# A change to a kernel

A Trainium2 kernel in raw Bass. Each change is traced through the code before it is run; then its result is given, and at the end why.

## The inputs

From the reference program:

~~~python
kernel_name = 'mk_seq_preln_d1_jaxref_r8_7d34bc'
_drawn_inputs = setup_inputs
def setup_inputs(seed: int=0):
    np.random.seed(seed)
    _w = jnp.asarray
    def _L0_attn_setup():
        import jax, jax.numpy as jnp
        import numpy as np
        key = jax.random.key(seed)
        k1, k2, k3 = jax.random.split(key, 3)
        N, S, D = (8, 256, 128)
        x = jax.random.normal(k1, (N, S, D), dtype=jnp.float32)
        std = np.sqrt(2.0 / D).astype(np.float32)
        w_lhs = jax.random.normal(k2, (1, 1, D), dtype=jnp.float32) * std
        w_rhs = jax.random.normal(k3, (1, 1, D), dtype=jnp.float32) * std
        return {'x': x, 'w_lhs': w_lhs, 'w_rhs': w_rhs}
    _L0_attn_in = _L0_attn_setup()
    def _L0_ffn_setup():
        import math
        import jax, jax.numpy as jnp
        import numpy as np
        TOP_K = 2
        _GELU_C = math.sqrt(2.0 / math.pi)
        def gelu_new(x):
            return 0.5 * x * (1.0 + jnp.tanh(_GELU_C * (x + 0.044715 * x * x * x)))
        key = jax.random.key(seed)
        ks = jax.random.split(key, 6)
        B, T, C, E, H = (2, 256, 128, 8, 512)
        s_in = 1.0 / math.sqrt(C)
        s_hid = 1.0 / math.sqrt(H)
        return {'x': jax.random.normal(ks[0], (B, T, C), dtype=jnp.float32), 'router_w': jax.random.normal(ks[1], (E, C), dtype=jnp.float32) * s_in, 'w_fc': jax.random.normal(ks[2], (E, C, H), dtype=jnp.float32) * s_in, 'b_fc': jax.random.normal(ks[3], (E, H), dtype=jnp.float32) * 0.02, 'w_proj': jax.random.normal(ks[4], (E, H, C), dtype=jnp.float32) * s_hid, 'b_proj': jax.random.normal(ks[5], (E, C), dtype=jnp.float32) * 0.02}
    _L0_ffn_in = _L0_ffn_setup()
    _d = {'L0_attn_x': _L0_attn_in['x'], 'L0_attn_w_lhs': _L0_attn_in['w_lhs'], 'L0_attn_w_rhs': _L0_attn_in['w_rhs'], 'L0_ffn_router_w': _L0_ffn_in['router_w'], 'L0_ffn_w_fc': _L0_ffn_in['w_fc'], 'L0_ffn_b_fc': _L0_ffn_in['b_fc'], 'L0_ffn_w_proj': _L0_ffn_in['w_proj'], 'L0_ffn_b_proj': _L0_ffn_in['b_proj']}
    _x0 = _d['L0_attn_x']
    _d['L0_attn_x'] = jax.random.normal(jax.random.fold_in(jax.random.key(seed), 1), (4, 1024, 128), dtype=_x0.dtype)
    del _x0
    return _d
def setup_inputs(seed=0):
    import zlib
    import numpy as np
    out = dict(_drawn_inputs(seed))
    spreads = {}
    factors = {'L0_ffn_b_fc': 6.116, 'L0_ffn_b_proj': 4.093}
    for name, (base, spread) in spreads.items():
        noise = np.random.default_rng([zlib.crc32(name.encode()), seed]).standard_normal(out[name].shape)
        drawn = base * np.exp(spread * noise) if base else spread * noise
        out[name] = jnp.asarray(drawn.astype(out[name].dtype))
    for name, factor in factors.items():
        out[name] = (out[name] * factor).astype(out[name].dtype)
    return out
~~~

## The kernel

This version passes the check below. Parts that the changes do not touch are left out, as marked.

~~~python
import math
from contextlib import ExitStack
import concourse.bass as bass
from concourse import mybir
P = 128
F32 = mybir.dt.float32
F32R = mybir.dt.float32r
F16 = mybir.dt.float16
U32 = mybir.dt.uint32
I32 = mybir.dt.int32
ALU = mybir.AluOpType
ACT = mybir.ActivationFunctionType
AX_X = mybir.AxisListType.X
RMAX = bass.bass_isa.ReduceOp.max
EPS = 1e-5
TOP = 2.0 ** 14
TO_WHOLE = 1.5 * 2.0 ** 23
def preln_attention_moe(nc, x, w_lhs, w_rhs, router_wT, w_fc, b_fc, w_proj, b_proj, out):
    NT = x.shape[1]
    D = x.shape[2]
    E = router_wT.shape[1]
    HID = w_fc.shape[2]
    HC = HID // P
    B = 4
    BT = NT // B
    S = BT * P
    N = NT * P
    K = 2
    ROW = D + 4
    NUMBER, FIRST_EXPERT, GATES = D, D + 1, D + 2
    H = 2
    W = H * P
    NB = 8
    FULL = 3 * NB
    NTILES = FULL + (K * N + E * (P - 1)) // P - H * FULL
    TURNS = -(-NTILES // NB)
    NTABLE = TURNS * NB
    for n in (2, 3, 4):
        assert (K * n * S - E * (W - 1)) // W >= (n - 1) * NB
    GROUPS = [slice(0, NB), slice(NB, 2 * NB), slice(2 * NB, FULL), slice(FULL, NTABLE)]
    ORDER = list(range(2 * NB))
# ... lines 42 to 48 left out
    EARLY = FULL - 1 + 2 * E
    assert K * S == W * E
    UE = B
    assert (K * 2 * S + E * (W - 1)) // W < FULL and E <= NB and H == 2
    NH = 4
    NR = 2 * NB
    slots = nc.dram_tensor("slots", [E * N, ROW], F32, kind="Internal").ap()
    SPARE = K * N + E * W
    results = nc.dram_tensor("results", [SPARE + NTABLE * W, D], F32, kind="Internal").ap()
    assert D == P and NT % (B * 8) == 0 and E == 8
    with ExitStack() as ctx:
        def sb(name, shape, dt):
            return ctx.enter_context(nc.sbuf_tensor(name, shape, dt))
        def sem(name):
            return ctx.enter_context(nc.semaphore(name))
        TU = BT // 2
        UNITS = 2 * B
        HALF = TU * P
        AUG = D + 1 + E
        RING = 12
        assert HALF == 512 and TU == 4
        ROUNDS = [(b * BT + half * TU, b * BT + half * TU + TU) if b == B - 2 else (b * BT, (b + 1) * BT)
                  for b in range(B) for half in range(2 if b == B - 2 else 1)]
        ROUNDS_BY = [sum(stop <= (b + 1) * BT for _, stop in ROUNDS) for b in range(B)]
# ... lines 73 to 93 left out
        moments = sb("moments", [P, 2, TU, 2], F32)
        var_eps = sb("var_eps", [P, 4, TU], F32)
        neg_mean = sb("neg_mean", [P, 2, TU], F32)
# ... lines 97 to 101 left out
        moments2 = sb("moments2", [P, 2, TU, 2], F32)
        var2 = sb("var2", [P, 2, TU], F32)
        neg_mean2 = sb("neg_mean2", [P, 2, TU], F32)
# ... lines 105 to 143 left out
        before = sb("before", [P, P], F16)
        ones16 = sb("ones16", [P, P], F16)
        stage = sb("stage", [P, 2, BT, ROW], F32)
        empty = raw_fc[:, 0:E * H * ROW].rearrange("p (e h r) -> p e h r", e=E, h=H)
        region = sb("region", [P, E], F32)
# ... lines 149 to 178 left out
        xs = [xs_all[:, a, :, :] for a in range(NB)]
        xT = h_all[:, 0:NH * W].bitcast(F16).rearrange("p (a n) -> p a n", a=NH)
        biased = h_all[:, NH * W:2 * NH * W].rearrange("p (a h d) -> p a h d", a=NH, h=H)
        hid = raw_fc[:, :].rearrange("p (a c n) -> p a c n", a=NH, c=HC)
# ... lines 183 to 188 left out
        bank = [ctx.enter_context(nc.psum_tensor(f"bank{i}", [P, 512], F32)) for i in range(2)]
        sc_ps = ctx.enter_context(nc.psum_tensor("sc_ps", [P, 4, 512], F32))
        av_ps = ctx.enter_context(nc.psum_tensor("av_ps", [P, 2, 512], F32))
        att = av_ps[:, :, :].rearrange("p a (t c) -> p (a t) c", t=2)
        def halves(r):
            start, stop = ROUNDS[r]
            return slice(start % BT // TU, (start % BT + stop - start) // TU)
        def within(r):
            start, stop = ROUNDS[r]
            return slice(start % BT, start % BT + stop - start)
        def rank_at(r):
            start, stop = ROUNDS[r]
            n = (stop - start) // TU * (TU + 1) * E
            return bank[1][:, 0:n] if r + 1 < len(ROUNDS) else av_ps[:, 0, 256:256 + n]
        x0_in = sem("x0_in")
        x_in = [sem(f"x_in{i}") for i in range(B)]
        rw_in = sem("rw_in")
# ... lines 206 to 213 left out
        stats_made = sem("stats_made")
        moments_made = sem("moments_made")
        var_made = sem("var_made")
        spread_made = sem("spread_made")
        mean_turned = sem("mean_turned")
        rstd_made = sem("rstd_made")
        shift_made = sem("shift_made")
        h_made = sem("h_made")
        second_h_made = sem("second_h_made")
# ... lines 223 to 251 left out
        ln2_stats = sem("ln2_stats")
        ln2_moments = sem("ln2_moments")
        ln2_var = sem("ln2_var")
        ln2_mean = sem("ln2_mean")
        ln2_rstd = sem("ln2_rstd")
        ln2_shift = sem("ln2_shift")
        h2_made = sem("h2_made")
        h2hi_made = sem("h2hi_made")
# ... lines 260 to 296 left out
        N_CONSTS = 24 + len(GROUPS) + len(ends)
        FIRST = [(r, c) for r in range(TU) for c in range(2)]
        SECOND = [(4, 0), (5, 0), (4, 1), (6, 0), (5, 1), (7, 0), (6, 1), (7, 1)]
        BLOCKS = FIRST + SECOND
        MAXES = len(FIRST) + len(SECOND)
        EXPS = 2 * BT
        def kept(r):
            return sc_ps[:, r % TU, :]
        def block_bank(n):
            r, c = BLOCKS[n]
            if n < len(FIRST):
                return kept(r) if c == 0 else bank[r % 2][:, :]
            return bank[(r + 1) % 2][:, :] if c == 0 else kept(r)
        def exp_source(n):
            if n < BT:
                return bank[(n // 2 + 1) % 2][:, :] if n % 2 else kept(n // 2)
            return kept(n - BT) if n < BT + TU else again[:, n - BT - TU, :]
        def exp_rows(n):
            if n < BT:
                return (n // 2, TU + n // 2)[n % 2]
            return (n - TU, n - BT - TU)[n >= BT + TU]
        SCORED_WITH = {9: 2, 11: 4, 13: 6}
        SCORED = [n for n in range(MAXES) if n not in SCORED_WITH]
        SHIFTS = BT + TU
        GROUP = 4
        def route_bank(b):
            return av_ps[:, 0, :] if b == 0 else bank[1][:, :]
        def normalised(u, t):
            if u >= 2:
                return h_made, 2 + TU * (u - 2) + t + 1
            if t >= 2:
                return second_h_made, 2 * u + t - 1
            return (h_made, third_h_made)[u], t + 1
        def scored_at(b, n):
            return len(SCORED) * b + SCORED.index(n) + 1
        def shifted_at(b, n):
            return SHIFTS * b + n + 1
        def attended_at(m):
            return m // GROUP + 1
        def maxed_at(b, n):
            return MAXES * b + n + 1
        def exp_at(b, n):
            return EXPS * b + n + 1
        def second_turn(u):
            return sc_ps[:, TU - 1 - u, :]
        def token_tile(u, t):
            return u * TU + t
        PIECES = BT
        def piece(i):
            return raw_fc[:, i * HID:(i + 1) * HID], wfc_hi[:, i, :], wfc_lo[:, i, :]
        def over(ap, n):
            return ap.unsqueeze(1).to_broadcast([P, n, E])
        def per(ap, n):
            return ap.unsqueeze(2).to_broadcast([P, n, E])
# ... lines 351 to 497 left out
        def halves_of(k):
            return H if ORDER[k] < FULL else 1
        def returned_by(k):
            return 16 * sum(halves_of(j) for j in range(k % NR, k, NR))
        def run_each_tile(load_experts, step, lag, between):
            opened = set()
            for k in range(NTILES):
                turn = ORDER[k] // NB
                if turn not in opened:
                    if 0 < turn < len(GROUPS):
                        between(turn)
                    load_experts(turn)
                    opened.add(turn)
                step(k, k % NB)
            for k in range(NTILES, NTILES + lag):
                step(k, k % NB)
        DIGIT = E.bit_length() - 1
        def no_experts(turn):
            pass
        def expert_loader(engine, digits):
            def load_experts(turn):
                if turn not in digits:
                    digits[turn] = engine.value_load(turn_experts[0:1, turn:turn + 1], min_val=0, max_val=E ** NB - 1)
            return load_experts
        def expert_of(digits, k):
            turn, place = divmod(ORDER[k], NB)
            return (digits[turn] >> (DIGIT * place)) & (E - 1)
# ... lines 525 to 533 left out
        def up_ps(k, c):
            w = halves_of(k) * P
            return sc_ps[:, (up_bank[k] + c * w // 512) % 4, c * w % 512:c * w % 512 + w]
        def tile_there(k):
            return 0 <= k < NTILES
        def up_at(k):
            return k + 1
        def turned_at(k):
            return max(k - 1, 1 if k < 2 else 2)
        def pair(u):
            if u < UE:
                return (hT_hi, hT_lo)[u // 2][:, u % 2, :].bitcast(F32)
            return (raw_fc, raw_proj)[u // 2 - 2][:, u % 2 * TU * K * D:(u % 2 + 1) * TU * K * D]
        assert S == TU * K * D
        LATE = NTILES - 5
        def down_done(k):
            return (late_down, k - LATE + 1) if k >= LATE else (stepped, k + 4)
        @block.sync
        def _(sp):
            sp.dma_start(res[:, 0:TU, :], x[:, 0:TU, :]).then_inc(x0_in, 16)
            sp.dma_start(res[:, TU:BT, :], x[:, TU:BT, :]).then_inc(x_in[0], 16)
            sp.dma_start(w_d[:, 0:1], w_lhs).then_inc(w_in, 16)
            sp.dma_start(w_d[:, 1:2], w_rhs).then_inc(w_in, 16)
            sp.dma_start(rwT[:, :], router_wT).then_inc(rw_in, 16)
            for b in range(1, B):
                sp.dma_start(res[:, b * BT:(b + 1) * BT, :], x[:, b * BT:(b + 1) * BT, :]).then_inc(x_in[b], 16)
            sp.dma_start(bfc[:, :, :], b_fc).then_inc(small_in, 16)
            sp.dma_start(bpr[:, :, :], b_proj.unsqueeze(0).to_broadcast([P, E, D])).then_inc(small_in, 16)
            sp.dma_start(raw_fc[:, :], w_fc.rearrange("c e h -> c (e h)")).then_inc(wfc_in, 16)
            sp.dma_start(raw_proj[:, :], w_proj.rearrange("p e c d -> p (e c d)")).then_inc(wpr_in, 16)
            sp.wait_ge(emptied, 32)
            for a in range(2):
                sp.wait_ge(dispatched[a], 16 * K * BT)
            sp.wait_ge(table_made, 1)
            def more_dispatched(group):
                if group < 3:
                    sp.wait_ge(dispatched[group - 1], 16 * K * 2 * BT)
                sp.wait_ge(table_made, group + 1)
            def load(k, a):
                rows = halves_of(k) * P
                start = sp.value_load(tile_start[0:1, ORDER[k]:ORDER[k] + 1], min_val=0, max_val=E * N - rows)
                if k >= NB:
                    sp.wait_ge(stepped, turned_at(k - NB))
                    sp.wait_ge(row_made, k - NB + 1)
                sp.dma_start(xs[a][:, 0:halves_of(k), :],
                             slots[bass.ds(start, rows), :].rearrange("(p h) r -> p h r", h=halves_of(k))).then_inc(xs_in[a], 16)
            run_each_tile(no_experts, load, 0, more_dispatched)
            both = results[0:K * N, :].rearrange("(p t k) d -> p t (k d)", p=P, k=K)
            for first, stop, done in ((0, UE, EARLY), (UE, 2 * B, NTILES)):
                for a in range(NR):
                    sp.wait_ge(returned[a], 16 * sum(halves_of(k) for k in range(a, done, NR)))
                for u in range(first, stop):
                    sp.dma_start(pair(u), both[:, u * TU:(u + 1) * TU, :].rearrange("p t x -> p (t x)")).then_inc(results_in[u], 16)
            for u in range(UE, 2 * B):
                sp.wait_ge(added, u + 1)
                sp.dma_start(out[:, u * TU:(u + 1) * TU, :], res[:, u * TU:(u + 1) * TU, :]).then_inc(stored, 16)
            sp.wait_ge(stored, 16 * 2 * B)
        @block.gpsimd
        def _(pool):
            for m in (ident, ident16):
                pool.memset(m[:, :], 0.0).then_inc(consts, 1)
            pool.memset(minus_half[:, :], -0.5).then_inc(consts, 1)
            pool.memset(euler[:, :], math.e).then_inc(consts, 1)
            pool.iota(expert_id[:, :, :], pattern=[[0, BT], [1, E]], base=0, channel_multiplier=0,
                      allow_small_or_imprecise_dtypes=True).then_inc(consts, 1)
            pool.iota(lane[:, :], pattern=[[1, 2 * E]], base=0, channel_multiplier=0,
                      allow_small_or_imprecise_dtypes=True).then_inc(consts, 1)
            pool.iota(region[:, :], pattern=[[N, E]], base=0, channel_multiplier=0,
                      allow_small_or_imprecise_dtypes=True).then_inc(consts, 1)
            pool.iota(next_slot[:, :], pattern=[[N, E]], base=0, channel_multiplier=0,
                      allow_small_or_imprecise_dtypes=True).then_inc(consts, 1)
            pool.iota(row_id[:, :], pattern=[[K, NT]], base=0, channel_multiplier=K * NT,
                      allow_small_or_imprecise_dtypes=True).then_inc(consts, 1)
            for of in GROUPS:
                pool.iota(tile_id[:, of], pattern=[[1, of.stop - of.start]], base=0, channel_multiplier=0,
                          allow_small_or_imprecise_dtypes=True).then_inc(consts, 1)
                pool.iota(tile_at[:, of], pattern=[[P if of.start == FULL else W, of.stop - of.start]], base=0, channel_multiplier=0,
                          allow_small_or_imprecise_dtypes=True).then_inc(consts, 1)
            for zeros in ends:
                pool.memset(zeros[:, 0:E], 0.0).then_inc(consts, 1)
            for a in range(NB):
                ins = pool.memset(digit[:, a:a + 1], float(E ** a))
            ins.then_inc(consts, 1)
            pool.iota(place[:, :], pattern=[[1, H]], base=0, channel_multiplier=H,
                      allow_small_or_imprecise_dtypes=True).then_inc(consts, 1)
            pool.iota(small_place[:, :], pattern=[[0, 1]], base=0, channel_multiplier=1,
                      allow_small_or_imprecise_dtypes=True).then_inc(consts, 1)
            pool.iota(spare[:, :, :], pattern=[[W, NTABLE], [1, H]], base=SPARE, channel_multiplier=H,
                      allow_small_or_imprecise_dtypes=True).then_inc(consts, 1)
            pool.memset(taken[:, :, TU:TU + 1, :], 0.0).then_inc(consts, 1)
            pool.memset(ones16[:, :], 1.0).then_inc(consts, 1)
            pool.memset(ones_r[:, :].bitcast(F32), 1.0).then_inc(consts, 1)
            pool.memset(neg_cols[:, :, :], 0.0).then_inc(consts, 1)
            pool.memset(h_aug[:, :, :, D:D + 1], 1.0).then_inc(consts, 1)
            def scale(u):
                pool.wait_ge(moments_made, u + 1)
                if u >= 2:
                    pool.wait_ge(shift_made, u - 1)
                pool.tensor_scalar(neg_mean[:, u % 2, :], moments[:, u % 2, :, 0], -1.0, 1.0, ALU.mult, ALU.mult).then_inc(mean_turned, 1)
                pool.wait_ge(var_made, u + 1)
                if u >= 2:
                    if u < 4:
                        pool.wait_ge(*normalised(u - 2, 1))
                    pool.wait_ge(*normalised(u - 2, TU - 1))
                    pool.wait_ge(spread_made, u - 1)
                pool.tensor_tensor(rstd[:, u % 2, :], var_eps[:, u % 4, :], minus_half[:, 0:TU], ALU.pow).then_inc(rstd_made, 1)
                pool.wait_ge(rstd_made, u + 1)
                pool.wait_ge(mean_turned, u + 1)
                pool.tensor_tensor(shift[:, u % 2, :], neg_mean[:, u % 2, :], rstd[:, u % 2, :], ALU.mult).then_inc(shift_made, 1)
            def scale_ln2(u):
                mine = rstd2[:, (u // 2) % 2, (u % 2) * TU:(u % 2 + 1) * TU]
                pool.wait_ge(ln2_moments, u + 1)
                pool.tensor_scalar(neg_mean2[:, u % 2, :], moments2[:, u % 2, :, 0], -1.0, 1.0, ALU.mult, ALU.mult).then_inc(ln2_mean, 1)
                pool.wait_ge(ln2_var, u + 1)
                if u >= 2:
                    pool.wait_ge(h2hi_made, u - 1)
                if u >= 4:
                    pool.wait_ge(gap_made, u // 2 - 1)
                pool.tensor_tensor(mine, var2[:, u % 2, :], minus_half[:, 0:TU], ALU.pow).then_inc(ln2_rstd, 1)
                pool.wait_ge(ln2_rstd, u + 1)
                pool.wait_ge(ln2_mean, u + 1)
                pool.tensor_tensor(shift2[:, u % 2, :], neg_mean2[:, u % 2, :], mine, ALU.mult).then_inc(ln2_shift, 1)
            def low_part(i):
                raw, hi, lo = piece(i)
                pool.wait_ge(w_scaled, i + 1)
                pool.tensor_tensor(lo, raw, hi, ALU.subtract).then_inc(w_split, 1)
            def beside_sums(u):
                pool.wait_ge(inv_made, u + 1)
            EMPTY_PIECES = -(-E * H * ROW // HID)
            assert EMPTY_PIECES + 3 == PIECES
            def clear_empty():
                pool.wait_ge(w_split, EMPTY_PIECES)
                pool.memset(empty, 0.0).then_inc(empty_made, 1)
                pool.wait_ge(empty_made, 1)
                pool.iota(empty[:, :, :, NUMBER], pattern=[[W, E], [1, H]], base=K * N, channel_multiplier=H,
                          allow_small_or_imprecise_dtypes=True).then_inc(empty_made, 1)
            def store_empty(half):
                pool.wait_ge(empty_made, 2)
                first = slots.rearrange("(e n) r -> e n r", e=E)[:, 0:W, :].rearrange("e (p h) r -> p e (h r)", h=H)
                of = slice(half * E // 2, (half + 1) * E // 2)
                pool.dma_start(first[:, of, :], empty[:, of, :, :].rearrange("p e h r -> p e (h r)")).then_inc(emptied, 16)
            def dispatch(b, i):
                t, k = divmod(i, K)
                n = b * BT + t
                pool.wait_ge(h2lo_made, n // TU + 1)
                pool.wait_ge(meta_made, next(r for r, (_, stop) in enumerate(ROUNDS) if n < stop) + 1)
                if n == 0:
                    pool.wait_ge(emptied, 32)
                pool.indirect_dma_start(out=slots[:, :], out_offset=bass.IndirectOffsetOnAxis(ap=slot[:, n, k:k + 1], axis=0),
                                        in_=stage[:, b % 2, t, :], in_offset=None).then_inc(dispatched[b % 2], 16)
            def gate_powers(r):
                mine = within(r)
                pool.wait_ge(gap_made, r + 1)
                if r >= 1:
                    pool.wait_ge(slots_made, 4 * r)
                pool.tensor_tensor(gate2[:, mine], euler[:, mine], gap[:, mine], ALU.pow).then_inc(gate_exp, 1)
            PACE_OWN = (11, 12, 13, 14, 15)
            PACE_MAX = (0, 2, 4)
            PACE_NEXT = (0, 1, 2, 3, 4, 5, 6, 7)
            SCATTERS = K * BT
            assert len(PACE_OWN) + len(PACE_MAX) + len(PACE_NEXT) == SCATTERS
            def dispatch_own(b, part):
                for i, n in enumerate(PACE_OWN):
                    if (i >= 2) != part:
                        continue
                    pool.wait_ge(exp_made, exp_at(b + 1, n))
                    dispatch(b, i)
            def dispatch_max(b):
                for i, n in enumerate(PACE_MAX):
                    pool.wait_ge(max_made, maxed_at(b + 2, n))
                    dispatch(b, len(PACE_OWN) + i)
            def dispatch_next(b, part):
                for i, n in enumerate(PACE_NEXT):
                    if i // 4 == part:
                        pool.wait_ge(exp_made, exp_at(b + 2, n))
                        dispatch(b, len(PACE_OWN) + len(PACE_MAX) + i)
# ... lines 710 to 713 left out
            scale(1)
            pool.wait_ge(shift_made, 2)
            for t in range(2):
                pool.tensor_scalar(h_aug[:, 0, TU + t, 0:D], res[:, token_tile(1, t), :], rstd[:, 1, t:t + 1], shift[:, 1, t:t + 1],
# ... lines 718 to 779 left out
            LAST_SCATTERS = {4: range(0, 8), 5: range(8, SCATTERS)}
            def give_back(k, a):
                pool.wait_ge(row_made, k + 1)
                pool.wait_ge(gated_made, k + 1)
                for h in range(halves_of(k)):
                    pool.indirect_dma_start(out=results[:, :], out_offset=bass.IndirectOffsetOnAxis(ap=result_row[a][:, h:h + 1], axis=0),
                                            in_=gated[a][h], in_offset=None).then_inc(returned[a], 16)
            def step(k, a):
                for i in LAST_SCATTERS.get(k, ()):
                    dispatch(B - 1, i)
                if k >= 4:
                    if k < NTILES - 6:
                        pool.wait_ge(stepped, up_at(k))
                    give_back(k - 4, (k - 4) % NR)
            run_each_tile(no_experts, step, 4, lambda group: None)
        @block.scalar
        def _(act):
            def normalise(u, t):
                act.wait_ge(shift_made, u + 1)
                b = u // 2
                if b >= 2:
                    act.wait_ge(av_done, attended_at(EXPS * (b - 1) - 1))
                act.activation(h_aug[:, b % 2, (u % 2) * TU + t, 0:D], res[:, token_tile(u, t), :], ACT.Identity,
                               bias=shift[:, u % 2, t:t + 1], scale=rstd[:, u % 2, t:t + 1]).then_inc(h_made, 1)
            def high_parts(u):
                act.wait_ge(h_turned, u + 1)
                b = u // 2
                cols = slice((u % 2) * HALF, (u % 2 + 1) * HALF)
                src = bank[u % 2 if u < 2 else 0][:, :]
                act.activation(hT_hi[:, b % 2, cols], src, ACT.Copy).then_inc(hThi_made, 1)
                act.activation(q_hi[:, b % 2, cols], src, ACT.Copy, scale=w_d[:, 2:3]).then_inc(qhi_made, 1)
            def keep_rows(u):
                act.wait_ge(neg_turned, u + 1)
                act.activation(neg_rows[:, :], bank[0][:, :], ACT.Copy).then_inc(rows_made, 1)
            def keep_again(b, r):
                act.wait_ge(max_made, maxed_at(b, 2 * r + 1))
                act.activation(again[:, r, :], block_bank(2 * r + 1), ACT.Copy).then_inc(again_kept, 1)
            def exponent(b, n):
                m = EXPS * b + n
                if n < SHIFTS:
                    act.wait_ge(shifted, shifted_at(b, n))
                else:
                    act.wait_ge(again_shifted, TU * b + n - SHIFTS + 1)
                if m >= RING:
                    act.wait_ge(av_done, attended_at(m - RING))
                act.activation(probT[:, m % RING, :], exp_source(n), ACT.Exp).then_inc(exp_made, 1)
            def make_h2(u, t):
                act.wait_ge(ln2_shift, u + 1)
                b = u // 2
                n = token_tile(u, t)
                if u >= 2:
                    act.wait_ge(h2lo_made, u - 1)
                scale = rstd2[:, b % 2, (u % 2) * TU + t:(u % 2) * TU + t + 1]
                bias = shift2[:, u % 2, t:t + 1]
                act.activation(h2[:, u % 2, t, :], res[:, n, :], ACT.Identity, bias=bias, scale=scale).then_inc(h2_made, 1)
            def high_h2(u):
                act.wait_ge(h2_made, TU * (u + 1))
                b = u // 2
                if b >= 2:
                    act.wait_ge(dispatched[b % 2], 16 * K * BT * (b // 2))
                high = stage[:, b % 2, (u % 2) * TU:(u % 2 + 1) * TU, :].bitcast(F16)[:, :, 0:D]
                act.activation(high, h2[:, u % 2, :, :], ACT.Copy).then_inc(h2hi_made, 1)
            def split_weights(i):
                raw, hi, lo = piece(i)
                if i == 0:
                    act.wait_ge(scales_made, 1)
                act.activation(hi, raw, ACT.Copy, scale=scale_up[:, 0:1])
                act.activation(raw, raw, ACT.Copy, scale=scale_up[:, 0:1]).then_inc(w_scaled, 1)
# ... lines 848 to 907 left out
            def copy_xT(k, a):
                if k < 3:
                    act.wait_ge(first_turned, k + 1)
                else:
                    act.wait_ge(stepped, turned_at(k))
                n = 2 * halves_of(k) * P
                act.activation(xT[:, a % NH, 0:n], bank[a % 2][:, :].bitcast(F16)[:, 0:n], ACT.Copy).then_inc(xT_made, 1)
            def gelu(k, a):
                e = expert_of(digits, k)
                act.wait_ge(stepped, up_at(k))
                if k >= NH:
                    act.wait_ge(*down_done(k - NH))
                for c in range(HC):
                    ins = act.activation(hid[:, a % NH, c, 0:halves_of(k) * P], up_ps(k, c), ACT.Gelu_apprx_tanh,
                                         bias=bfc[:, e, c:c + 1], scale=scale_down[:, 0:1])
                ins.then_inc(gelu_done, 1)
# ... lines 924 to 950 left out
        def _(pe):
            def stay_busy(n):
                for _ in range(n):
                    pe.matmul(av_ps[:, 1, :], busy[:, 0:P], busy[:, :], start=True, stop=True, skip_group_check=True)
            pe.wait_ge(busy_made, 1)
            stay_busy(16)
            pe.wait_ge(consts, N_CONSTS - 2)
            pe.wait_ge(ident_made, 1)
            def turn_h(u):
                b = u // 2
                o = bank[u % 2 if u < 2 else 0]
                for t in range(TU):
                    pe.wait_ge(*normalised(u, t))
                    mm = pe.transpose(o[:, t * P:(t + 1) * P], h_aug[:, b % 2, (u % 2) * TU + t, 0:D], ident[:, :])
                mm.then_inc(h_turned, 1)
                if u < 2:
                    for t in range(TU):
                        mm = pe.transpose(second_turn(u)[:, t * P:(t + 1) * P], h_aug[:, 0, u * TU + t, 0:D], ident[:, :])
                    mm.then_inc(h_turned_again, 1)
            def parts_made(u):
                pe.wait_ge(hThi_made, u + 1)
                pe.wait_ge(qhi_made, u + 1)
                pe.wait_ge(hTlo_made, u + 1)
                pe.wait_ge(qlo_made, u + 1)
            def score(b, n):
                r, c = BLOCKS[n]
                rows = slice(r * P, (r + 1) * P)
                cols = slice(c * HALF, (c + 1) * HALF)
                a = b % 2
# ... lines 980 to 984 left out
                if first and n == 1:
                    pe.wait_ge(qlo_made, 1)
                pe.matmul(o, q_hi[:, a, rows], hT_hi[:, a, cols], start=True, stop=False, skip_group_check=True)
                if first:
                    pe.wait_ge(hTlo_made, c + 1)
                pe.matmul(o, q_hi[:, a, rows], hT_lo[:, a, cols], start=False, stop=False, skip_group_check=True)
                if first:
                    pe.wait_ge(qlo_made, 1)
                mm = pe.matmul(o, q_lo[:, a, rows], hT_hi[:, a, cols], start=False, stop=True, skip_group_check=True)
                if n in SCORED:
                    mm.then_inc(scored, 1)
            def turn_negs(u):
                pe.wait_ge(negs_made, u + 1)
                for t in range(TU):
                    mm = pe.transpose(bank[0][:, t * P:(t + 1) * P], neg_cols[:, t, :], ident[:, :])
                mm.then_inc(neg_turned, 1)
            def shift_scores(n):
                pe.matmul(exp_source(n), ones_r[:, :], neg_rows[:, :], start=False, stop=True, skip_group_check=True).then_inc(shifted, 1)
            def spread_rows():
                pe.matmul(bank[1][:, :], ones_r[:, :], neg_rows[:, :], start=True, stop=True, skip_group_check=True).then_inc(rows_spread, 1)
            def attend(b, n, parts=range(TU)):
                m = EXPS * b + n
                if 0 in parts:
                    pe.wait_ge(exp_made, m + 1)
                for t in parts:
                    mm = pe.matmul(att[:, t, 0:AUG], probT[:, m % RING, t * P:(t + 1) * P], h_aug[:, b % 2, exp_rows(n), :],
                                   start=(n % BT == 0 and t % 2 == 0), stop=(n % BT == BT - 1), skip_group_check=True)
                if m % GROUP == GROUP - 1 and TU - 1 in parts:
                    mm.then_inc(av_done, 1)
            def route(b, tiles=range(BT)):
                if 0 in tiles:
                    pe.wait_ge(rwlo_made, 1)
                for t in tiles:
                    rows = slice(t * P, (t + 1) * P)
                    o = route_bank(b)[:, 2 * t * E:2 * (t + 1) * E]
                    pe.matmul(o, hT_hi[:, b % 2, rows], rw_parts[:, :], start=True, stop=False, skip_group_check=True)
                    mm = pe.matmul(o[:, 0:E], hT_lo[:, b % 2, rows], rw_hi, start=False, stop=True, skip_group_check=True)
                if BT - 1 in tiles:
                    mm.then_inc(hrw_made, 1)
            def rank_round(r):
# ... lines 1025 to 1029 left out
                n = rank_ps.shape[1] // E
                mm = pe.matmul(rank_ps, before[:, :], mine.rearrange("p a t e -> p (a t e)"), start=True, stop=False,
                               skip_group_check=True)
                for i in range(n):
                    half, t = divmod(i, TU + 1)
                    if t < TU:
                        later_tiles = rank_ps[:, (i + 1) * E:n * E].rearrange("p (t e) -> p t e", e=E)
                        mm = pe.matmul(later_tiles, ones16[:, :], mine[:, half, t:t + 1, :].to_broadcast([P, n - 1 - i, E]), start=False,
                                       stop=(i == n - 2), skip_group_check=True)
                mm.then_inc(ranked, 1)
            turn_h(0)
# ... lines 1041 to 1157 left out
            def turn_slots(k, a):
                pe.wait_ge(xs_in[a], 16 * (k // NB + 1))
                if k >= 2:
                    pe.wait_ge(xT_made, k - 1)
                o = bank[a % 2][:, :].bitcast(F16)
                w = halves_of(k) * P
                for part in range(2):
                    for h in range(halves_of(k)):
                        x = xs[a][:, h, :].bitcast(F16)[:, part * D:(part + 1) * D]
                        mm = pe.transpose(o[:, part * w + h * P:part * w + (h + 1) * P], x, ident16[:, :])
                if k < 3:
                    mm.then_inc(first_turned, 1)
            def up(k, a):
# ... lines 1171 to 1175 left out
                for c in range(HC):
                    o = up_ps(k, c)
                    of = slice(c * P, (c + 1) * P)
                    pe.matmul(o, wfc_hi[:, e, of], xT[:, a % NH, 0:w], start=True, stop=False, skip_group_check=True)
                    pe.matmul(o, wfc_hi[:, e, of], xT[:, a % NH, w:2 * w], start=False, stop=False, skip_group_check=True)
                    mm = pe.matmul(o, wfc_lo[:, e, of], xT[:, a % NH, 0:w], start=False, stop=True, skip_group_check=True)
                mm.then_inc(stepped, 1)
            def down(k, a):
# ... lines 1184 to 1192 left out
                for h in range(halves_of(k)):
                    rows = slice(h * P, (h + 1) * P)
                    o = av_ps[:, a % 2, h * D:(h + 1) * D]
                    for c in range(HC):
                        mm = pe.matmul(o, hid[:, a % NH, c, rows], wpr[:, e, c, :], start=(c == 0 and h == 0), stop=(c == HC - 1), skip_group_check=True)
                if k >= LATE:
                    mm.then_inc(late_down, 1)
            def step(k, a):
                if tile_there(k + 2):
                    turn_slots(k + 2, (a + 2) % NB)
                if 0 < k < NTILES:
                    up(k, a)
                if k >= 2:
                    down(k - 2, (a - 2) % NB)
                if k == 3:
                    pe.wait_ge(biased_made, 1)
                    rank_round(len(ROUNDS) - 1)
# ... lines 1210 to 1220 left out
            run_each_tile(load_experts, step, 2, lambda group: pe.wait_ge(table_made, group + 1))
        @block.vector
        def _(dve):
            def take_stats(u):
                if u < 2:
                    dve.wait_ge((x0_in, x_in[0])[u], 16)
                else:
                    dve.wait_ge(x_in[u // 2], 16)
                for t in range(TU):
                    ins = dve.bn_stats(stats[:, u % 2, t, :], res[:, token_tile(u, t), :])
                ins.then_inc(stats_made, 1)
                dve.wait_ge(stats_made, u + 1)
                if u >= 2:
                    dve.wait_ge(mean_turned, u - 1)
                for t in range(TU):
                    ins = dve.bn_aggr(moments[:, u % 2, t, :], stats[:, u % 2, t, :])
                ins.then_inc(moments_made, 1)
                dve.wait_ge(moments_made, u + 1)
                if u >= 4:
                    dve.wait_ge(rstd_made, u - 3)
                dve.tensor_scalar(var_eps[:, u % 4, :], moments[:, u % 2, :, 1], EPS, None, ALU.add).then_inc(var_made, 1)
            def take_spread(u):
                dve.wait_ge(var_made, u + 1)
                dve.wait_ge(rstd_made, u + 1)
                at = slice((u % 2) * TU, (u % 2 + 1) * TU)
                dve.tensor_tensor(spread[:, (u // 2) % 2, at], var_eps[:, u % 4, :], rstd[:, u % 2, :], ALU.mult).then_inc(spread_made, 1)
            def low_hT(u):
                dve.wait_ge(hThi_made, u + 1)
                b = u // 2
                cols = slice((u % 2) * HALF, (u % 2 + 1) * HALF)
                src = second_turn(u) if u < 2 else bank[0][:, :]
                if u < 2:
                    dve.wait_ge(h_turned_again, u + 1)
                else:
                    dve.wait_ge(qhi_made, u + 1)
                dve.tensor_tensor(hT_lo[:, b % 2, cols], src, hT_hi[:, b % 2, cols].bitcast(F32), ALU.subtract).then_inc(hTlo_made, 1)
            def low_q(u):
                dve.wait_ge(qhi_made, u + 1)
                b = u // 2
                cols = slice((u % 2) * HALF, (u % 2 + 1) * HALF)
                src = second_turn(u) if u < 2 else bank[0][:, :]
                dve.scalar_tensor_tensor(out=q_lo[:, b % 2, cols], in0=src, scalar=w_d[:, 2:3], in1=q_hi[:, b % 2, cols].bitcast(F32),
                                         op0=ALU.mult, op1=ALU.subtract).then_inc(qlo_made, 1)
            def low_parts(u):
                low_hT(u)
                low_q(u)
            def keep_hrw(b):
                dve.wait_ge(hrw_made, b + 1)
                o = route_bank(b)[:, 0:2 * BT * E].rearrange("p (t j e) -> p t e j", j=2, e=E)
                dve.tensor_reduce(h_aug[:, b % 2, :, D + 1:AUG], o, AX_X, ALU.add).then_inc(hrw_kept, 1)
                dve.wait_ge(hrw_kept, b + 1)
                dve.wait_ge(spread_made, 2 * b + 2)
                if b >= 2:
                    dve.wait_ge(lg_made, 2 * b - 2)
                dve.tensor_tensor(x_logits[:, b % 2, :, :], h_aug[:, b % 2, :, D + 1:AUG], bc(spread[:, b % 2, :], BT), ALU.mult).then_inc(xlogits_made, 1)
            chain = [0]
            def link(ins):
                chain[0] += 1
                ins.then_inc(dve_chain, 1)
                dve.wait_ge(dve_chain, chain[0])
            def find_peaks(i):
                if i == 0:
                    dve.wait_ge(wfc_in, 16)
                dve.tensor_reduce(piece_peak[:, i:i + 1], piece(i)[0], AX_X, ALU.max,
                                  apply_absolute_value=True).then_inc(piece_peaks, 1)
            def join_peaks():
                dve.wait_ge(piece_peaks, PIECES)
                dve.tensor_reduce(peak[:, :], piece_peak[:, :], AX_X, ALU.max).then_inc(peak_made, 1)
            def find_scales():
                dve.wait_ge(peaks_made, 1)
                link(dve.tensor_scalar(peaks[:, :], peaks[:, :], 2.0 ** -90, 2.0 ** 100, ALU.max, ALU.min))
                link(dve.tensor_scalar(pow2[:, :].bitcast(U32), peaks[:, :].bitcast(U32), 0x7F800000, None, ALU.bitwise_and))
                link(dve.reciprocal(scale_up[:, :], pow2[:, :]))
                link(dve.tensor_scalar(scale_up[:, :], scale_up[:, :], TOP, None, ALU.mult))
                dve.sem_inc(scales_made, 1)
                link(dve.tensor_scalar(scale_down[:, :], pow2[:, :], 1.0 / TOP, None, ALU.mult))
            def row_max(b, n):
                r, c = BLOCKS[n]
                if n in SCORED_WITH:
                    dve.wait_ge(shifted, shifted_at(b, SCORED_WITH[n]))
                else:
                    dve.wait_ge(scored, scored_at(b, n))
                dve.tensor_reduce(neg_piece[:, r // TU, r % TU, c:c + 1], block_bank(n), AX_X, ALU.max, negate=True).then_inc(max_made, 1)
            def shift_again(b, r):
                dve.wait_ge(rows_spread, b + 1)
                dve.wait_ge(again_kept, TU * b + r + 1)
                dve.tensor_tensor(again[:, r, :], again[:, r, :], bank[1][:, :], ALU.add).then_inc(again_shifted, 1)
            def join_max(u):
                b, half = divmod(u, 2)
                dve.wait_ge(max_made, maxed_at(b, (7, 15)[half]))
                dve.tensor_reduce(neg_max[:, half, :], neg_piece[:, half, :, :], AX_X, ALU.min).then_inc(neg_chain, 1)
                dve.wait_ge(neg_chain, 2 * u + 1)
                if u >= 1:
                    dve.wait_ge(neg_turned, u)
                dve.tensor_copy(neg_cols[:, :, 0].bitcast(F32R), neg_max[:, half, :]).then_inc(neg_chain, 1)
                dve.wait_ge(neg_chain, 2 * u + 2)
                dve.tensor_tensor(neg_cols[:, :, 1], neg_max[:, half, :], neg_cols[:, :, 0], ALU.subtract).then_inc(negs_made, 1)
            def bc(ap, n=BT):
                return ap.unsqueeze(2).to_broadcast([P, n, E])
            def add_attention(u):
                b, half = divmod(u, 2)
                dve.wait_ge(av_done, attended_at(EXPS * b + (7, 15)[half]))
                dve.reciprocal(inv_sum[:, half, :], att[:, :, D]).then_inc(inv_made, 1)
                dve.wait_ge(inv_made, u + 1)
                for t in range(TU):
                    n = token_tile(u, t)
                    ins = dve.scalar_tensor_tensor(out=res[:, n, :], in0=att[:, t, 0:D], scalar=inv_sum[:, half, t:t + 1],
                                                   in1=res[:, n, :], op0=ALU.mult, op1=ALU.add)
                ins.then_inc(res_made, 1)
                dve.tensor_tensor(lg_part[:, :, :], att[:, :, D + 1:AUG], bc(inv_sum[:, half, :], TU), ALU.mult).then_inc(lgpart_made, 1)
            def add_logits(u):
                b, half = divmod(u, 2)
                dve.wait_ge(lgpart_made, u + 1)
                dve.wait_ge(xlogits_made, b + 1)
                at = slice(half * TU, (half + 1) * TU)
                dve.tensor_tensor(lg[:, at, :], lg_part[:, :, :], x_logits[:, b % 2, at, :], ALU.add).then_inc(lg_made, 1)
            def nothing():
                pass
            def take_stats2(u, between=nothing):
                dve.wait_ge(res_made, u + 1)
                for t in range(TU):
                    between()
                    ins = dve.bn_stats(stats2[:, u % 2, t, :], res[:, token_tile(u, t), :])
                ins.then_inc(ln2_stats, 1)
            def take_moments2(u, between=nothing):
                between()
                dve.wait_ge(ln2_stats, u + 1)
                if u >= 2:
                    dve.wait_ge(ln2_mean, u - 1)
                for t in range(TU):
                    ins = dve.bn_aggr(moments2[:, u % 2, t, :], stats2[:, u % 2, t, :])
                ins.then_inc(ln2_moments, 1)
                between()
                dve.wait_ge(ln2_moments, u + 1)
                if u >= 2:
                    dve.wait_ge(ln2_rstd, u - 1)
                dve.tensor_scalar(var2[:, u % 2, :], moments2[:, u % 2, :, 1], EPS, None, ALU.add).then_inc(ln2_var, 1)
            def ln2_steps(u):
                dve.wait_ge(res_made, u + 1)
                for t in range(TU):
                    ins = dve.bn_stats(stats2[:, u % 2, t, :], res[:, token_tile(u, t), :])
                    if t == TU - 1:
                        ins.then_inc(ln2_stats, 1)
                    yield
                take_moments2(u)
            def split_h2(u):
                b = u // 2
                dve.wait_ge(h2hi_made, u + 1)
                part = stage[:, b % 2, (u % 2) * TU:(u % 2 + 1) * TU, :].bitcast(F16)
                dve.tensor_tensor(part[:, :, D:2 * D], h2[:, u % 2, :, :], part[:, :, 0:D], ALU.subtract).then_inc(h2lo_made, 1)
            done = [0]
            def route_link(ins):
                done[0] += 1
                ins.then_inc(route_chain, 1)
            def route_settle():
                dve.wait_ge(route_chain, done[0])
            def note(ins):
                chain[0] += 1
                ins.then_inc(dve_chain, 1)
            def settle():
                dve.wait_ge(dve_chain, chain[0])
# ... lines 1382 to 1413 left out
            def find_gap(r):
                mine = within(r)
                b = ROUNDS[r][0] // BT
                route_link(dve.tensor_tensor(step_down[:, mine], best[:, mine, 1], best[:, mine, 0], ALU.subtract))
                route_settle()
                dve.wait_ge(ln2_rstd, ROUNDS[r][1] // TU)
                if r >= 1:
                    dve.wait_ge(gate_exp, r)
                dve.tensor_tensor(gap[:, mine], step_down[:, mine], rstd2[:, b % 2, mine], ALU.mult).then_inc(gap_made, 1)
            def keep_ranks(r):
                rank_ps = rank_at(r)
                n = rank_ps.shape[1]
                mine = within(r)
                found = rank_ps.rearrange("p (a t e) -> p a t e", t=TU + 1, e=E)[:, :, 0:TU, :]
                dve.wait_ge(ranked, r + 1)
                dve.tensor_tensor(rank[:, mine, :].rearrange("p (a t) e -> p a t e", t=TU), found,
                                  next_slot[:, :].unsqueeze(1).unsqueeze(1).to_broadcast([P, n // ((TU + 1) * E), TU, E]), ALU.add).then_inc(ranks_made, 1)
                dve.wait_ge(ranks_made, r + 1)
                dve.tensor_tensor(next_slot[:, :], next_slot[:, :], rank_ps[:, n - E:n], ALU.add).then_inc(ranks_kept, 1)
            def find_slots(r, between=nothing):
                at, mine = slice(*ROUNDS[r]), within(r)
                b = ROUNDS[r][0] // BT
                rows = stage[:, b % 2, mine, :]
                for k in range(K):
                    route_link(dve.tensor_tensor(pick[k][:, mine, :], pick[k][:, mine, :], rank[:, mine, :], ALU.mult))
# ... lines 1439 to 1450 left out
                if b >= 2:
                    dve.wait_ge(dispatched[b % 2], 16 * K * BT * (b // 2))
                dve.reciprocal(rows[:, :, GATES], gate_sum[:, mine]).then_inc(slots_made, 1)
                between()
                dve.wait_ge(slots_made, 4 * r + 3)
                dve.tensor_tensor(rows[:, :, GATES + 1], rows[:, :, GATES], gate2[:, mine], ALU.mult).then_inc(slots_made, 1)
                between()
                dve.wait_ge(slots_made, 4 * r + 4)
                dve.tensor_scalar(rows[:, :, FIRST_EXPERT], first_id[0][:, mine], 2.0 * E, None, ALU.add)
                dve.tensor_copy(rows[:, :, NUMBER], row_id[:, at]).then_inc(meta_made, 1)
            first_table = make_table(dve, note, settle, 0)
            dve.memset(busy[:, :], 1.0).then_inc(busy_made, 1)
# ... lines 1463 to 1469 left out
            for u in range(2):
                dve.wait_ge(shift_made, u + 1)
                for t in range(2, TU):
                    dve.tensor_scalar(h_aug[:, 0, u * TU + t, 0:D], res[:, token_tile(u, t), :], rstd[:, u, t:t + 1], shift[:, u, t:t + 1],
# ... lines 1474 to 1479 left out
            def steps(of, n):
                for _ in range(n):
                    next(of, None)
# ... lines 1483 to 1566 left out
                    def second():
                        steps(second_table, 1)
                    norm = ln2_steps(2 * b)
                    def measure():
                        steps(norm, 1)
# ... lines 1572 to 1612 left out
            STEPS = {0: choose, 3: second_table, 4: second_table, 5: second_table, 6: late_table, 7: late_table, 8: late_table, 9: late_table,
                     10: small_table, 11: small_table, 12: small_table, 13: small_table}
            def beside(k, n=1):
                if k in STEPS:
                    steps(STEPS[k], n)
# ... lines 1618 to 1639 left out
            def add_bias(k, a):
                e, n = expert_of(digits, k), halves_of(k)
                dve.wait_ge(*down_done(k))
                o = av_ps[:, a % 2, 0:n * D].rearrange("p (h d) -> p h d", h=n)
                y = biased[:, a % NH, 0:n, :]
                dve.tensor_tensor(y, o, bpr[:, bass.ds(e, 1), :].to_broadcast([P, n, D]), ALU.add).then_inc(biased_made, 1)
            def gate(k, a):
                dve.wait_ge(biased_made, k + 1)
                if k >= NR:
                    dve.wait_ge(returned[k % NR], returned_by(k))
                for h in range(halves_of(k)):
                    beside(k + 3)
                    ins = dve.tensor_scalar(gated[k % NR][h], biased[:, a % NH, h, :], row_gate[:, a, h:h + 1], None, ALU.mult)
                ins.then_inc(gated_made, 1)
            def add_results(u):
                r = res[:, u * TU:(u + 1) * TU, :]
                both = pair(u).rearrange("p (t k d) -> p t k d", k=K, d=D)
                dve.wait_ge(results_in[u], 16)
                dve.tensor_tensor(r, r, both[:, :, 0, :], ALU.add).then_inc(summed, 1)
                dve.wait_ge(summed, u + 1)
                dve.tensor_tensor(r, r, both[:, :, 1, :], ALU.add).then_inc(added, 1)
            AHEAD = NH
            def rows_by(k):
                return min(NTILES, k + 1 + min(AHEAD, max(0, (k - FULL) // 2)))
            def step(k, a):
                if k == 0:
                    def pick():
                        steps(choose, 1)
# ... lines 1668 to 1692 left out
_INS = ['L0_attn_x', 'L0_attn_w_lhs', 'L0_attn_w_rhs', 'L0_ffn_router_w', 'L0_ffn_w_fc', 'L0_ffn_b_fc',
        'L0_ffn_w_proj', 'L0_ffn_b_proj']
def kernel(**inputs):
# ... lines 1696 to 1714 left out
    for name, a in laid.items():
        a = _np.ascontiguousarray(a)
        arrays[f"in_{name}_dram"] = a
        args.append(nc.dram_tensor(f"in_{name}_dram", a.shape, _mybir.dt.from_np(a.dtype), kind="ExternalInput").ap())
    out = nc.dram_tensor("out_0_dram", laid["x"].shape, _mybir.dt.float32, kind="ExternalOutput").ap()
# ... lines 1720 to 1724 left out
~~~

## The check

Each version is built for the chip and then run in the instruction-level simulator with its race detector on. The run must end, and the outputs must be finite and agree with the reference within bounds. A version can fail by a data race, a semaphore race, a deadlock, NaN or inf, wrong values, a read of memory that it has not written, or a refusal by the build. The simulator fills memory that was never written with NaN and refuses most reads of bytes that still belong to an earlier tile.

## Change 1, to the kernel above

~~~diff
--- before.py
+++ after.py
@@ -575,6 +575,9 @@
                 if k >= NB:
                     sp.wait_ge(stepped, turned_at(k - NB))
                     sp.wait_ge(row_made, k - NB + 1)
+                if k == 0:
+                    sp.dma_start(stage[:, 0, 0, 0:P].bitcast(F16)[:, 0:256], slots.bitcast(F16)[bass.ds(start, rows), 0:D], transpose=True).then_inc(x0_in, 16)
+                    sp.wait_ge(x0_in, 32)
                 sp.dma_start(xs[a][:, 0:halves_of(k), :],
                              slots[bass.ds(start, rows), :].rearrange("(p h) r -> p h r", h=halves_of(k))).then_inc(xs_in[a], 16)
             run_each_tile(no_experts, load, 0, more_dispatched)
~~~

### Trace

1. The diff has one hunk, in `load` on the sync engine, run when `k == 0`.
 - It adds a `transpose=True` DMA from `slots` viewed as F16, rows `start` to `start+rows`, columns 0:128. It writes `stage[:, 0, 0, 0:P]` viewed as F16 and increments `x0_in` by 16.
 - It adds `sp.wait_ge(x0_in, 32)` before the ordinary load of tile 0 into `xs[0]`.

2. Shapes. `x` has NT=32 token tiles, so BT=8, S=1024, N=4096, D=128, ROW=132. `ORDER[0]` is 0, so `halves_of(0)` is 2 and `rows` is 256. The F16 view of `slots` has 264 columns, and 0:128 of it gives a source of [256, 128]. The destination is 128 fp32, which is 256 F16, on 128 partitions: [128, 256]. This is the transposed shape.

3. Is the operation legal where it stands? The Trainium skill's DMA page asks for HWDGE, a destination in SBUF, a 2-byte dtype, a partition count that is a multiple of 16 and 32-byte alignment. The sync queue, SBUF, F16 and 128 or 256 rows meet the first four. The byte address of `stage` depends on left-out allocations, so alignment is not shown. The source start is a register value, as in the ordinary load below it. No printed line refuses it, though some doubt about the build remains.

4. Are the source bytes written? The queue has waited on `emptied` 32, on `dispatched[0]` and `dispatched[1]` at 16*2*8 = 256, and on `table_made` 1. The next DMA reads the same 256 rows in full. The transpose takes the first 256 bytes of each row, the high F16 half of `h2`. It reads nothing that the ordinary load does not read.

5. Does the extra use of `x0_in` disturb another wait? The first load of `res` takes it to 16, and `take_stats(0)` waits for 16. The new increment is issued only after batch 0 has been dispatched, which depends on those statistics. The vector engine's wait therefore lies long before it. The wait for 32 needs both DMAs whole. Nothing prevents completion, so neither a semaphore race nor a hang arises here. `k == 0` occurs once, so the count stops at 32.

6. Is a second transpose stream in flight? No other DMA in the printed lines has `transpose=True`, so the corruption of two concurrent streams has no partner there.

7. Who else uses the destination? `stage[:, b % 2, ...]` is staging for batches 0 and 2 in half 0. For batch 0, slot t=0 is written by `high_h2(0)`, `split_h2(0)` and the metadata writes, then read by `dispatch(0, 0)` and `dispatch(0, 1)`. The wait `dispatched[0] >= 256` covers all 16 scatters of batch 0, so those reads are finished.

8. Batch 2 uses the same bytes. In `high_h2(4)`, b=2 and the only reuse guard is `act.wait_ge(dispatched[b % 2], 16 * K * BT * (b // 2))`, which is 256. That is the same value for which the sync queue waits. It then writes `stage[:, 0, 0:4, :]` in F16 columns 0:128. `split_h2(4)` writes columns 128:256 after `h2hi_made` 5. The transpose writes F16 columns 0:256 of t=0, exactly both parts.

9. Could `table_made` order them? It places the transpose after some vector work. To be safe, either every batch 2 write must wait for the transpose, or the transpose must wait for batch 2's scatters. Scalar and vector engines have no printed wait on `x0_in` 32, and `high_h2(4)` waits only on `h2_made` 20 and `dispatched[0]` 256. `make_table` and the order of its calls are partly left out.

10. Suppose the table comes late, after `split_h2(4)`. Then `dispatch(2, 0)` on gpsimd reads `stage[:, 0, 0, :]` after `h2lo_made` and `meta_made`. The transpose waits for only 256 on `dispatched[0]`, while batch 2's scatters take it to 512. That value is waited for in `more_dispatched(1)`, eight tiles later. Whichever way the table falls, a write or a DMA read of batch 2 is unordered with the transpose.

11. Consequence on values: if the transpose lands between `split_h2(4)` and the scatters, the 128 tokens of tile 16 go out with foreign contents. If it lands earlier, they are overwritten and the values survive. Wrong values depend on timing; the missing order does not.

12. Weighing: shapes, source bytes and semaphore counts close. The destination does not. The forecast is a data race on `stage[:, 0, 0, 0:128]` between the transposing DMA and batch 2's `high_h2(4)`/`split_h2(4)` or its scatters. A build refusal of the transpose comes second, and wrong values third.

Verdict before the run: it fails with a data race (chance of passing: 5 in 100).

### Result

The version failed with a data race.

~~~text
RaceCondition: Single-core race (core 0)
WRITE(stage) without proper synchronization with prior op READ(stage) that updates dispatched0 to 288, but this WRITE only waited on dispatched0 >= 256. Both are SDMA packets (numbered per (queue, engine) ring, over the whole run, in the order their producers registered them): prior is packets on SWDGE queue 0 (qPoolDynamic) engines 0,1,2,3,4,5,6,7,8,9,10,11,12,13,14,15 (#35 on engine 0); current is packets on HWDGE queue of SP (qSPDynamicHW) engines 0,1,2,3,4,5,6,7,8,9,10,11,12,13,14,15 (#12 on engine 0): different DMA queues, and nothing but a waited semaphore orders packets across queues. R [cut]
Prior Instruction I-1271 :  PL DMACopy out=[dt.float32@slots_set:[[132, 32768], [1, 132]]] in=[dt.float32@stage_set:[[2112, 128], [1, 132]], dt.int32@slot_set+33:[[64, 128], [1, 1]], R[Pool_last_index_1269]] queue=qPoolDynamic mode=Copy oob_is_err=True cce_op=AluOpType.bypass single_packet=False ant_dge_precooked=False  update:S[dispatched0]+=16
Current Instruction I-81 :  SP DmaTransposeAnt out=[dt.float16@stage_set:[[4224, 128], [1, 256]]] in=[dt.float16@slots_set:R[SP_tmp_79][[264, 256], [1, 128]]] tile_src_rows=16 tile_src_cols=128  update:S[x0_in]+=16
~~~

## Trying a fix

Step 10 found it. `I-1271` is batch 2's second scatter, with `slot_set+33`, taking `dispatched0` to 288; `I-81` waited for 256 only. `xs[0]` suits as destination: the ordinary load overwrites it next, while waiting for 512 could hold back a load that batch 3 needs.

~~~diff
--- before.py
+++ after.py
@@ -577,5 +577,5 @@
                     sp.wait_ge(row_made, k - NB + 1)
                 if k == 0:
-                    sp.dma_start(stage[:, 0, 0, 0:P].bitcast(F16)[:, 0:256], slots.bitcast(F16)[bass.ds(start, rows), 0:D], transpose=True).then_inc(x0_in, 16)
+                    sp.dma_start(xs[a][:, 0, 0:P].bitcast(F16)[:, 0:256], slots.bitcast(F16)[bass.ds(start, rows), 0:D], transpose=True).then_inc(x0_in, 16)
                     sp.wait_ge(x0_in, 32)
                 sp.dma_start(xs[a][:, 0:halves_of(k), :],
~~~

The transpose now writes bytes that the ordinary load of tile 0 rewrites after `x0_in` reaches 32, and readers of `xs[0]` wait for `xs_in[0]`. It stands behind the same waits as that load, so earlier users of the bytes should be ordered alike. The address of `xs_all` comes from a left-out line, so its 32-byte alignment is the main new risk. The source and the semaphore counts stay as they were. A pass is likely. Chance of passing: 88 in 100.

The patched version passed the check.

The pass confirms that the move to `xs[0]` removes the race; it was not run on a chip. The patch cures the fault and adds no wait. It gives up the transposed rows' survival: the ordinary load overwrites them at once. "a load that batch 3 needs" guesses at left-out lines; the printed attention of batch 3 reads no `xs`. Of the readers of `xs[0]`, only `turn_slots` is printed with its wait on `xs_in[0]`; for any others the try rests on left-out lines.

## Why change 1 failed

The deciding rule is in the message: nothing but a waited semaphore orders packets across queues. The Trainium skill's DMA page agrees, and names the completion semaphore as the ordering an author has. Before the change sync never wrote `stage`, and `high_h2` and `find_slots` wait for 256 before batch 2 reuses it.

A chip could be harmed: a transpose landing before the scatter has read sends wrong rows to `slots` (not run).

The trace in hindsight. The forecast of a data race was right. Steps 8 to 10 decided it: one wait for 256 against batch 2's reuse of half 0, whose scatters take the count to 512.

Step 11 is false in "If it lands earlier, they are overwritten and the values survive". Between `high_h2(4)` and `split_h2(4)` the later write covers only F16 columns 128:256. The foreign high part stays, and the low part becomes `h2` minus it, rounded to F16; the effect is not run.

Step 3's doubt about the build is settled: the version built and ran up to the race. Step 2's shapes match the printed operands, [128, 256] and [256, 128]. Steps 9 and 10 rested on the left-out `make_table` for timing; the failing run had the scatter registered first. Step 12 left open whether the partner was `high_h2(4)`/`split_h2(4)` or a scatter; the message names a scatter.

To carry over. When a change adds a DMA that writes a double-buffered staging area, list every later batch that reuses that half, and check that the waited count covers their scatters too or that their writers wait for the new DMA.
